# Moving the weight and zero-point exactness checks later in the Vector engine's schedule, with new scratch slots

A Trainium2 kernel in raw Bass, reviewed for correctness before it was run.

## The reference

~~~python
import numpy as np
import jax
import jax.numpy as jnp
def _softmax(x, axis=-1):
    return jax.nn.softmax(x, axis=axis)
def _gelu(x):
    return jax.nn.gelu(x, approximate=True)
def _silu(x):
    return jax.nn.silu(x)
def _sigmoid(x):
    return jax.nn.sigmoid(x)
def _layernorm(x, axis=-1, eps=1e-05):
    m = jnp.mean(x, axis=axis, keepdims=True)
    v = jnp.var(x, axis=axis, keepdims=True)
    return (x - m) / jnp.sqrt(v + eps)
def _scatter_add(tgt, idx, src, axis=0):
    return tgt.at[idx].add(src)
def _segment_sum(src, seg, n):
    return jax.ops.segment_sum(src, seg, n)
kernel_name = 'mk_flamingo_gated_d1_seqx_r4_43e1e3'
def setup_inputs(seed: int=0):
    np.random.seed(seed)
    _w = jnp.asarray
    def _rec_inputs():
        import jax
        import jax.numpy as jnp
        _rk = jax.random.key(seed)
        x = -0.000125 + 0.9999 * jax.random.normal(jax.random.fold_in(_rk, 1), (2, 512, 1024), jnp.float32)
        _lenS = 512 - jax.random.randint(jax.random.fold_in(_rk, 7), (2,), 0, max(1, 512 // 4) + 1, jnp.int32)
        _lenS2 = 1024 - jax.random.randint(jax.random.fold_in(_rk, 8), (2,), 0, max(1, 1024 // 4) + 1, jnp.int32)
        _ctx_4096P = jax.random.normal(jax.random.fold_in(_rk, 11), (2, 16, 1024), jnp.float32)
        _ctx_4096c = jax.random.dirichlet(jax.random.fold_in(_rk, 511), 0.3 * jnp.ones((16,), jnp.float32), (2, 1024))
        _ctx_4096t = jnp.einsum('bsk,bkd->bsd', _ctx_4096c, _ctx_4096P)
        _ctx_4096t = _ctx_4096t * jax.lax.rsqrt(jnp.mean(jnp.square(_ctx_4096t)) + 1e-12) * 0.953939
        ctx_4096 = -5.72187e-05 + 0.999849 * (_ctx_4096t + 0.3 * jax.random.normal(jax.random.fold_in(_rk, 611), (2, 1024, 1024), jnp.float32))
        _g = jax.random.normal(jax.random.fold_in(_rk, 9001), (2, 1), jnp.float32)
        _g = jnp.sign(_g) * jnp.maximum(jnp.abs(_g), 1.0) + (_g == 0) * 1.0
        g_xattn = _g[0]
        g_ffn = _g[1]
        return (x, ctx_4096, g_xattn, g_ffn)
    x, ctx_4096, g_xattn, g_ffn = _rec_inputs()
    def _L0_xattn_setup():
        import jax, jax.numpy as jnp
        import numpy as np
        QMIN = 0.0
        QMAX = 255.0
        def fake_quant(x, scale, zp):
            s = scale.reshape(())
            z = zp.reshape(())
            q = jnp.clip(jnp.round(x / s + z), QMIN, QMAX)
            return (q - z) * s
        key = jax.random.key(seed)
        k1, k2 = jax.random.split(key)
        B, M, K, N = (4, 512, 1024, 1024)
        x1 = jax.random.normal(k1, (B, M, K), dtype=jnp.float32)
        x2 = jax.random.normal(k2, (B, K, N), dtype=jnp.float32)
        x1_scale = jnp.full((1,), 8.0 / 255.0, dtype=jnp.float32)
        x1_zp = jnp.full((1,), 128.0, dtype=jnp.float32)
        x2_scale = jnp.full((1,), 8.0 / 255.0, dtype=jnp.float32)
        x2_zp = jnp.full((1,), 128.0, dtype=jnp.float32)
        return {'x1': x1, 'x2': x2, 'x1_scale': x1_scale, 'x1_zp': x1_zp, 'x2_scale': x2_scale, 'x2_zp': x2_zp}
    _L0_xattn_all = _L0_xattn_setup()
    _L0_xattn_in = {k: v for k, v in _L0_xattn_all.items() if k in ('x1_scale', 'x1_zp', 'x2_scale', 'x2_zp')}
    del _L0_xattn_all
    def _L0_ffn_setup():
        import jax, jax.numpy as jnp
        import numpy as np
        def _simulate_fp8_e4m3(w):
            return w.astype(jnp.float8_e4m3fn).astype(jnp.float32)
        key = jax.random.key(seed)
        k_x, k_w, k_s, k_b = jax.random.split(key, 4)
        B, S, D_in, D_out = (4, 512, 1024, 1024)
        x = jax.random.normal(k_x, (B, S, D_in), dtype=jnp.bfloat16)
        w_real = jax.random.normal(k_w, (D_out, D_in), dtype=jnp.float32) * 0.02
        weight_scale = jnp.array([0.001], dtype=jnp.float32)
        weight = _simulate_fp8_e4m3(w_real / weight_scale)
        bias = jax.random.normal(k_b, (D_out,), dtype=jnp.float32) * 0.02
        return {'x': x, 'weight': weight, 'weight_scale': weight_scale, 'bias': bias}
    _L0_ffn_all = _L0_ffn_setup()
    _L0_ffn_in = {k: v for k, v in _L0_ffn_all.items() if k in ('weight', 'weight_scale', 'bias')}
    del _L0_ffn_all
    return {'x': x, 'ctx_4096': ctx_4096, 'g_xattn': g_xattn, 'g_ffn': g_ffn, 'L0_xattn_x1_scale': _L0_xattn_in['x1_scale'], 'L0_xattn_x1_zp': _L0_xattn_in['x1_zp'], 'L0_xattn_x2_scale': _L0_xattn_in['x2_scale'], 'L0_xattn_x2_zp': _L0_xattn_in['x2_zp'], 'L0_ffn_weight': _L0_ffn_in['weight'], 'L0_ffn_weight_scale': _L0_ffn_in['weight_scale'], 'L0_ffn_bias': _L0_ffn_in['bias']}
def reference(x, ctx_4096, g_xattn, g_ffn, L0_xattn_x1_scale, L0_xattn_x1_zp, L0_xattn_x2_scale, L0_xattn_x2_zp, L0_ffn_weight, L0_ffn_weight_scale, L0_ffn_bias):
    import jax
    import jax.numpy as jnp
    def _L0_xattn_ref(x1, x2, x1_scale, x1_zp, x2_scale, x2_zp):
        import jax, jax.numpy as jnp
        import numpy as np
        QMIN = 0.0
        QMAX = 255.0
        def fake_quant(x, scale, zp):
            s = scale.reshape(())
            z = zp.reshape(())
            q = jnp.clip(jnp.round(x / s + z), QMIN, QMAX)
            return (q - z) * s
        q1 = fake_quant(x1, x1_scale, x1_zp)
        q2 = fake_quant(x2, x2_scale, x2_zp)
        return jnp.matmul(q1, q2)
    def _L0_ffn_ref(x, weight, weight_scale, bias):
        import jax, jax.numpy as jnp
        import numpy as np
        def _simulate_fp8_e4m3(w):
            return w.astype(jnp.float8_e4m3fn).astype(jnp.float32)
        out_dtype = x.dtype
        w_deq = (weight * weight_scale).astype(out_dtype)
        out = jnp.einsum('bsi,oi->bso', x, w_deq)
        out = out + bias.astype(out_dtype)
        return out.astype(out_dtype)
    x = x + jnp.tanh(g_xattn[0]) * _L0_xattn_ref(_layernorm(x, axis=-1), ctx_4096, L0_xattn_x1_scale, L0_xattn_x1_zp, L0_xattn_x2_scale, L0_xattn_x2_zp)
    x = x + jnp.tanh(g_ffn[0]) * _L0_ffn_ref(_layernorm(x, axis=-1), L0_ffn_weight, L0_ffn_weight_scale, L0_ffn_bias)
    return x
_drawn_inputs = setup_inputs
def setup_inputs(seed=0):
    import zlib
    import numpy as np
    out = dict(_drawn_inputs(seed))
    spreads = {}
    factors = {'L0_ffn_bias': 64.0}
    for name, (base, spread) in spreads.items():
        noise = np.random.default_rng([zlib.crc32(name.encode()), seed]).standard_normal(out[name].shape)
        drawn = base * np.exp(spread * noise) if base else spread * noise
        out[name] = jnp.asarray(drawn.astype(out[name].dtype))
    for name, factor in factors.items():
        out[name] = (out[name] * factor).astype(out[name].dtype)
    return out
~~~

## The kernel before

This version passed the check below.

~~~python
import concourse.bass as bass
from concourse import mybir
from contextlib import ExitStack
def gated_quant_matmul_ffn_kernel(nc, x, ctx_kv, w_t, bias, params, out):
    fp32, bf16, fp16, u8 = mybir.dt.float32, mybir.dt.bfloat16, mybir.dt.float16, mybir.dt.uint8
    ALU = mybir.AluOpType
    ACT = mybir.ActivationFunctionType
    P = 128
    BATCH, SEQ, D = x.shape
    KT = D // P
    TPB = SEQ // P
    NT = BATCH * TPB
    HB = 512
    NH = D // HB
    KH = KT // NH
    EPS = 1e-5
    RING = 4
    SPLIT = 4
    DVE_CTX = 4
    LOOP = range(2, NT - 2)
    WARM = (90, 12)
    LIFT = 2.0 ** 10
    x_rows = x.rearrange("b (t p) d -> (b t) p d", p=P)
    out_rows = out.rearrange("b (t p) d -> (b t) p d", p=P)
    ctx_rows = ctx_kv.rearrange("b (k p) n -> b k p n", p=P)
    w_rows = w_t.rearrange("(k p) n -> k p n", p=P)
    def half(h):
        return slice(h * HB, (h + 1) * HB)
    def u8_count(b, k):
        return KT * b + k + 1 - (1 if (b, k) >= (0, DVE_CTX) else 0)
    def slot(t):
        return bass.ds(t, 1)
    def k_half(rows, h):
        return rows[:, h * KH:(h + 1) * KH, :].rearrange("p k m -> p (k m)")
    stack = ExitStack()
    with stack:
        def sb(name, shape, dt):
            return stack.enter_context(nc.sbuf_tensor(name, shape, dt))
        def pb(name, shape, dt):
            return stack.enter_context(nc.psum_tensor(name, shape, dt))
        def sem(name):
            return stack.enter_context(nc.semaphore(name))
        y = sb("y", [P, NT, D], fp32)
        x_u8 = sb("x_u8", [P, 2, D], u8)
        x_q = sb("x_q", [P, 2, D], bf16)
        norm = sb("norm", [P, D], fp32)
        ctx_raw = sb("ctx_raw", [P, KT, D], fp32)
        ctx_u8 = sb("ctx_u8", [P, RING, D], u8)
        ctx_q = sb("ctx_q", [P, KT, D], bf16)
        w_raw = sb("w_raw", [P, KT, D], fp32)
        w16 = sb("w16", [P, KT, D], fp16)
        aT = sb("aT", [P, NT, KT, P], bf16)
        n_hi = sb("n_hi", [P, NT, KT, P], fp16)
        n_lo = sb("n_lo", [P, NT, KT, P], fp16)
        bias_g = sb("bias_g", [P, D], fp32)
        ident = sb("ident", [P, P], fp32)
        ident_bf = sb("ident_bf", [P, P], bf16)
        par = sb("par", [P, 7], fp32)
        g1, g2, scale1, scale2, zero1, zero2, ws = (par[:, i:i + 1] for i in range(7))
        tanh_g = sb("tanh_g", [P, 2], fp32)
        inv2 = sb("inv2", [P, 1], fp32)
        nzero2 = sb("nzero2", [P, 1], fp32)
        scale1_sq = sb("scale1_sq", [P, 1], fp32)
        scale_product = sb("scale_product", [P, 1], fp32)
        att_unit = sb("att_unit", [P, 1], fp32)
        ffn_unit = sb("ffn_unit", [P, 1], fp32)
        neg_half = sb("neg_half", [P, 1], fp32)
        x_stats = sb("x_stats", [P, NT, NH, 6], fp32)
        x_mv = sb("x_mv", [P, NT, 2], fp32)
        x_var = sb("x_var", [P, NT], fp32)
        x_alpha = sb("x_alpha", [P, NT], fp32)
        x_gamma = sb("x_gamma", [P, NT], fp32)
        y_stats = sb("y_stats", [P, 2, NH, 6], fp32)
        y_mv = sb("y_mv", [P, 2, 2], fp32)
        y_var = sb("y_var", [P, 2], fp32)
        y_alpha = sb("y_alpha", [P, 2], fp32)
        ones_col = sb("ones_col", [P, 1], fp32)
        zeros_u8 = sb("zeros_u8", [P, 2], u8)
        w_differs = sb("w_differs", [P, 3, D], u8)
        inexact = sb("inexact", [P, KT + 2], fp32)
        inexact_sum = sb("inexact_sum", [1, 1], mybir.dt.int32)
        rowsT = sb("rowsT", [P, D], fp32)
        att_bank, ffn_bank, yT_bank = pb("att_bank", [P, D], fp32), pb("ffn_bank", [P, D], fp32), pb("yT_bank", [P, D], fp32)
        xT_bank = pb("xT_bank", [P, 2, D], bf16)
        first_banks = (att_bank, yT_bank, ffn_bank)
        params_in, bias_in = sem("params_in"), sem("bias_in")
        x_in = [sem(f"x_in{i}") for i in range(NT)]
        ctx_in = [sem(f"ctx_in{i}") for i in range(KT)]
        w_in = [sem(f"w_in{i}") for i in range(KT)]
        out_written = sem("out_written")
        pool_const, ident_ready = sem("pool_const"), sem("ident_ready")
        tanh_ready, par_chain, par_ready = sem("tanh_ready"), sem("par_chain"), sem("par_ready")
        bias_ready = sem("bias_ready")
        x_stats_ready, x_mv_ready, x_var_ready = sem("x_stats_ready"), sem("x_mv_ready"), sem("x_var_ready")
        x_alpha_ready, x_gamma_ready = sem("x_alpha_ready"), sem("x_gamma_ready")
        x_u8_ready, x_q_ready, xT_ready, aT_ready = sem("x_u8_ready"), sem("x_q_ready"), sem("xT_ready"), sem("aT_ready")
        ctx_u8_dve = sem("ctx_u8_dve")
        ctx_u8_ready, ctx_q_pool, ctx_q_dve = sem("ctx_u8_ready"), sem("ctx_q_pool"), sem("ctx_q_dve")
        w16_pool, w16_act = sem("w16_pool"), sem("w16_act")
        att_done, y_ready, y_stats_ready, y_mv_ready = sem("att_done"), sem("y_ready"), sem("y_stats_ready"), sem("y_mv_ready")
        y_var_ready = sem("y_var_ready")
        y_alpha_ready, norm_ready, yT_ready = sem("y_alpha_ready"), sem("norm_ready"), sem("yT_ready")
        hi_ready, lo_ready, y_bias_ready = sem("hi_ready"), sem("lo_ready"), sem("y_bias_ready")
        ffn_done, out_ready = sem("ffn_done"), sem("out_ready")
        zeros_checked, w_checked = sem("zeros_checked"), sem("w_checked")
        inexact_counted, inexact_ready = sem("inexact_counted"), sem("inexact_ready")
        gen_x_in, gen_ctx_in, gen_out_written = sem("gen_x_in"), sem("gen_ctx_in"), sem("gen_out_written")
        gen_ctx_u8_ready, gen_ctx_ready, gen_x_u8_ready = sem("gen_ctx_u8_ready"), sem("gen_ctx_ready"), sem("gen_x_u8_ready")
        gen_norm_ready, gen_normT_ready, gen_rowsT_ready = sem("gen_norm_ready"), sem("gen_normT_ready"), sem("gen_rowsT_ready")
        gen_att_done, gen_y_ready, gen_stats_ready = sem("gen_att_done"), sem("gen_y_ready"), sem("gen_stats_ready")
        gen_mv_ready, gen_var_ready, gen_alpha_ready = sem("gen_mv_ready"), sem("gen_var_ready"), sem("gen_alpha_ready")
        gen_bias_ready, gen_ffn_done, gen_out_ready = sem("gen_bias_ready"), sem("gen_ffn_done"), sem("gen_out_ready")
        dve_gate = sem("dve_gate")
        def any_inexact(engine):
            engine.wait_ge(inexact_ready, 1)
            return engine.value_load(inexact_sum[0:1, 0:1]) > 0
        block = stack.enter_context(nc.Block())
        @block.sync
        def _(sp):
            def load_x(t):
                sp.dma_start(y[:, t, :], x_rows[t]).then_inc(x_in[t], 16)
            def load_ctx(b, k):
                if b == 1:
                    if k == DVE_CTX:
                        sp.wait_ge(ctx_u8_dve, 1)
                    else:
                        sp.wait_ge(ctx_u8_ready, u8_count(0, k))
                sp.dma_start(ctx_raw[:, k, :], ctx_rows[b, k]).then_inc(ctx_in[k], 16)
            sp.dma_start(par[:, :], params).then_inc(params_in, 16)
            load_x(0)
            load_x(1)
            load_ctx(0, 0)
            load_ctx(0, 1)
            load_x(2)
            for k in range(2, KT - 2):
                load_ctx(0, k)
            load_x(3)
            for k in range(KT - 2, KT):
                load_ctx(0, k)
            for k in range(KT):
                sp.dma_start(w_raw[:, k, :], w_rows[k]).then_inc(w_in[k], 16)
            sp.dma_start(bias_g[:, :], bias.partition_broadcast(P)).then_inc(bias_in, 16)
            for k in range(KH):
                load_ctx(1, k)
            load_x(TPB)
            for k in range(KH, KT):
                load_ctx(1, k)
            for t in range(TPB + 1, NT):
                load_x(t)
            with sp.Fori(0, NT) as t:
                for h in range(NH):
                    sp.wait_ge(out_ready, NH * t + h + 1)
                    sp.dma_start(out_rows[t][:, half(h)], y[:, t, half(h)]).then_inc(out_written, 16)
            general = any_inexact(sp)
            sp.wait_ge(out_written, 16 * NT * NH)
            with sp.If(general):
                sp.dma_start(y[:, :, :], x_rows.rearrange("t p d -> p t d")).then_inc(gen_x_in, 16)
                for b in range(BATCH):
                    if b > 0:
                        sp.wait_ge(gen_att_done, TPB * b)
                    sp.dma_start(ctx_raw[:, :, :], ctx_rows[b].rearrange("k p n -> p k n")).then_inc(gen_ctx_in, 16)
                with sp.Fori(0, NT) as t:
                    sp.wait_ge(gen_out_ready, t + 1)
                    sp.dma_start(out_rows[t], y[:, t, :]).then_inc(gen_out_written, 16)
                sp.wait_ge(gen_out_written, 16 * NT)
        @block.gpsimd
        def _(pool):
            nc.gpsimd.memset(neg_half[:, :], -0.5).then_inc(pool_const, 1)
            nc.gpsimd.memset(ones_col[:, :], 1.0).then_inc(pool_const, 1)
            nc.gpsimd.memset(ident[:, :], 0.0).then_inc(pool_const, 1)
            pool.wait_ge(pool_const, 3)
            nc.gpsimd.affine_select(out=ident[:, :], in_=ident[:, :], compare_op=ALU.not_equal, fill=1.0, base=0,
                                    pattern=[[-1, P]], channel_multiplier=1).then_inc(pool_const, 1)
            pool.wait_ge(pool_const, 4)
            nc.gpsimd.tensor_copy(ident_bf[:, :], ident[:, :]).then_inc(ident_ready, 1)
            def x_root(t):
                pool.wait_ge(x_var_ready, t + 1)
                nc.gpsimd.tensor_tensor(x_alpha[:, t:t + 1], x_var[:, t:t + 1], neg_half[:, :],
                                        ALU.pow).then_inc(x_alpha_ready, 1)
            def y_root(t, s):
                pool.wait_ge(y_var_ready, t + 1)
                nc.gpsimd.tensor_tensor(y_alpha[:, s:s + 1], y_var[:, s:s + 1], neg_half[:, :],
                                        ALU.pow).then_inc(y_alpha_ready, 1)
            def centre_ctx(b, k):
                pool.wait_ge(ctx_u8_ready, u8_count(b, k))
                nc.gpsimd.tensor_scalar(ctx_q[:, k, :], ctx_u8[:, k % RING, :], nzero2[:, :], 1.0, ALU.add,
                                        ALU.mult).then_inc(ctx_q_pool, 1)
            def cast_w(k):
                pool.wait_ge(w_in[k], 16)
                nc.gpsimd.tensor_scalar(w16[:, k, :], w_raw[:, k, :], 1.0, 1.0, ALU.mult,
                                        ALU.mult).then_inc(w16_pool, 1)
            def add_bias(t):
                pool.wait_ge(norm_ready, t + 1)
                nc.gpsimd.tensor_tensor(y[:, t, :], y[:, t, :], bias_g[:, :], ALU.add).then_inc(y_bias_ready, 1)
            pool.wait_ge(par_ready, 1)
            x_root(0)
            x_root(1)
            centre_ctx(0, 0)
            centre_ctx(0, 1)
            x_root(2)
            centre_ctx(0, 2)
            centre_ctx(0, 3)
            x_root(3)
            for k in range(3):
                cast_w(k)
            y_root(0, 0)
            cast_w(3)
            cast_w(4)
            cast_w(5)
            y_root(1, 1)
            pool.wait_ge(bias_in, 16)
            nc.gpsimd.tensor_scalar(bias_g[:, :], bias_g[:, :], tanh_g[:, 1:2], 1.0, ALU.mult,
                                    ALU.mult).then_inc(bias_ready, 1)
            pool.wait_ge(bias_ready, 1)
            add_bias(0)
            pool.wait_ge(att_done, TPB)
            centre_ctx(1, 0)
            y_root(2, 0)
            centre_ctx(1, 1)
            add_bias(1)
            centre_ctx(1, 2)
            centre_ctx(1, 3)
            y_root(3, 1)
            centre_ctx(1, 4)
            x_root(TPB)
            centre_ctx(1, 5)
            centre_ctx(1, 6)
            add_bias(2)
            centre_ctx(1, 7)
            x_root(TPB + 1)
            add_bias(3)
            y_root(TPB, 0)
            x_root(TPB + 2)
            x_root(TPB + 3)
            with pool.Fori(LOOP.start + 1, LOOP.stop) as t:
                add_bias(t + 1)
                y_root(t + 2, 0)
            add_bias(NT - 1)
            with pool.If(any_inexact(pool)):
                with pool.Fori(0, NT) as t:
                    pool.wait_ge(gen_var_ready, t + 1)
                    nc.gpsimd.tensor_tensor(y_alpha[:, 0:1], y_var[:, 0:1], neg_half[:, :],
                                            ALU.pow).then_inc(gen_alpha_ready, 1)
        @block.scalar
        def _(act):
            act.wait_ge(params_in, 16)
            nc.scalar.activation(tanh_g[:, :], par[:, 0:2], ACT.Tanh).then_inc(tanh_ready, 1)
            def quantise_ctx(b, k):
                act.wait_ge(ctx_in[k], 16 * (b + 1))
                if b == 0 and k >= RING:
                    act.wait_ge(ctx_q_pool, k - RING + 1)
                if b == 1 and k < RING:
                    act.wait_ge(ctx_q_dve, k + 1)
                if b == 1 and k >= RING:
                    act.wait_ge(ctx_q_pool, SPLIT + k - RING + 1)
                nc.scalar.activation(ctx_u8[:, k % RING, :], ctx_raw[:, k, :], ACT.Identity, bias=zero2,
                                     scale=inv2[:, :]).then_inc(ctx_u8_ready, 1)
            def cast_w(k):
                act.wait_ge(w_in[k], 16)
                nc.scalar.copy(w16[:, k, :], w_raw[:, k, :]).then_inc(w16_act, 1)
            def keep_xT(t, s):
                act.wait_ge(xT_ready, t + 1)
                nc.scalar.copy(aT[:, t, :, :].rearrange("p k m -> p (k m)"), xT_bank[:, s, :]).then_inc(aT_ready, 1)
            def keep_high(t):
                for h in range(NH):
                    act.wait_ge(yT_ready, NH * t + h + 1)
                    nc.scalar.copy(k_half(n_hi[:, t], h), yT_bank[:, half(h)]).then_inc(hi_ready, 1)
            act.wait_ge(par_ready, 1)
            quantise_ctx(0, 0)
            quantise_ctx(0, 1)
            keep_xT(0, 0)
            quantise_ctx(0, 2)
            keep_xT(1, 1)
            quantise_ctx(0, 3)
            keep_xT(2, 0)
            for k in range(DVE_CTX + 1, KT):
                quantise_ctx(0, k)
            keep_xT(3, 1)
            keep_high(0)
            cast_w(6)
            cast_w(7)
            quantise_ctx(1, 0)
            keep_high(1)
            for k in range(1, 7):
                quantise_ctx(1, k)
            keep_high(2)
            quantise_ctx(1, 7)
            with act.Fori(LOOP.start, LOOP.stop) as t:
                keep_high(t + 1)
                keep_xT(t + 2, 0)
            keep_high(NT - 1)
        @block.vector
        def _(dve):
            dve.wait_ge(params_in, 16)
            nc.vector.reciprocal(inv2[:, :], scale2).then_inc(par_chain, 1)
            nc.vector.tensor_tensor(scale_product[:, :], scale1, scale2, ALU.mult).then_inc(par_chain, 1)
            nc.vector.tensor_tensor(scale1_sq[:, :], scale1, scale1, ALU.mult).then_inc(par_chain, 1)
            nc.vector.tensor_scalar(nzero2[:, :], zero2, -1.0, None, ALU.mult).then_inc(par_chain, 1)
            dve.wait_ge(tanh_ready, 1)
            dve.wait_ge(par_chain, 4)
            nc.vector.tensor_tensor(att_unit[:, :], scale_product[:, :], tanh_g[:, 0:1], ALU.mult).then_inc(par_chain, 1)
            nc.vector.tensor_scalar(ffn_unit[:, :], tanh_g[:, 1:2], ws, 1.0 / LIFT, ALU.mult,
                                    ALU.mult).then_inc(par_ready, 1)
            def x_statistics(t):
                dve.wait_ge(x_in[t], 16)
                for h in range(NH):
                    nc.vector.bn_stats(x_stats[:, t, h, :], y[:, t, half(h)]).then_inc(x_stats_ready, 1)
                dve.wait_ge(x_stats_ready, NH * (t + 1))
                nc.vector.bn_aggr(x_mv[:, t, :], x_stats[:, t, :, :].rearrange("p h s -> p (h s)")).then_inc(x_mv_ready, 1)
                dve.wait_ge(x_mv_ready, t + 1)
                nc.vector.tensor_scalar(x_var[:, t:t + 1], x_mv[:, t, 1:2], EPS, scale1_sq[:, :], ALU.add,
                                        ALU.mult).then_inc(x_var_ready, 1)
            def x_shift(t):
                dve.wait_ge(x_alpha_ready, t + 1)
                nc.vector.tensor_scalar(x_gamma[:, t:t + 1], x_mv[:, t, 0:1], x_alpha[:, t:t + 1], zero1, ALU.mult,
                                        ALU.subtract).then_inc(x_gamma_ready, 1)
            def quantise_x(t, s):
                dve.wait_ge(x_gamma_ready, t + 1)
                nc.vector.tensor_scalar(x_u8[:, s, :], y[:, t, :], x_alpha[:, slot(t)], x_gamma[:, slot(t)], ALU.mult,
                                        ALU.subtract).then_inc(x_u8_ready, 1)
            def centre_x(t, s):
                dve.wait_ge(x_u8_ready, t + 1)
                nc.vector.tensor_scalar(x_q[:, s, :], x_u8[:, s, :], zero1, None, ALU.subtract).then_inc(x_q_ready, 1)
            def quantise_ctx(k):
                dve.wait_ge(ctx_in[k], 16)
                dve.wait_ge(ctx_q_pool, k - RING + 1)
                nc.vector.tensor_scalar(ctx_u8[:, k % RING, :], ctx_raw[:, k, :], inv2[:, :], zero2, ALU.mult,
                                        ALU.add).then_inc(ctx_u8_dve, 1)
            def centre_ctx(k):
                if k == DVE_CTX:
                    dve.wait_ge(ctx_u8_dve, 1)
                else:
                    dve.wait_ge(ctx_u8_ready, u8_count(0, k))
                nc.vector.tensor_scalar(ctx_q[:, k, :], ctx_u8[:, k % RING, :], zero2, None,
                                        ALU.subtract).then_inc(ctx_q_dve, 1)
            def add_attention(t, bank, halves=range(NH)):
                dve.wait_ge(att_done, t + 1)
                for h in halves:
                    nc.vector.scalar_tensor_tensor(out=y[:, t, half(h)], in0=bank[:, half(h)], scalar=att_unit[:, :],
                                                   in1=y[:, t, half(h)], op0=ALU.mult, op1=ALU.add).then_inc(y_ready, 1)
            def y_variance(s):
                return nc.vector.tensor_scalar(y_var[:, s:s + 1], y_mv[:, s, 1:2], EPS, LIFT ** -2, ALU.add, ALU.mult)
            def y_statistics(t, s):
                for h in range(NH):
                    dve.wait_ge(y_ready, NH * t + h + 1)
                    dve.sem_inc(dve_gate)
                    nc.vector.bn_stats(y_stats[:, s, h, :], y[:, t, half(h)]).then_inc(y_stats_ready, 1)
                dve.wait_ge(y_stats_ready, NH * t + NH)
                dve.sem_inc(dve_gate)
                nc.vector.bn_aggr(y_mv[:, s, :], y_stats[:, s, :, :].rearrange("p h s -> p (h s)")).then_inc(y_mv_ready, 1)
                dve.wait_ge(y_mv_ready, t + 1)
                y_variance(s).then_inc(y_var_ready, 1)
            def normalise(t, s, first=False):
                dve.wait_ge(y_alpha_ready, t + 1)
                if not first:
                    dve.wait_ge(yT_ready, NH * t)
                nc.vector.tensor_scalar(norm[:, :], y[:, t, :], y_mv[:, s, 0:1], y_alpha[:, s:s + 1], ALU.subtract,
                                        ALU.mult).then_inc(norm_ready, 1)
            def keep_low(t):
                for h in range(NH):
                    dve.wait_ge(hi_ready, NH * t + h + 1)
                    nc.vector.tensor_tensor(k_half(n_lo[:, t], h), yT_bank[:, half(h)], k_half(n_hi[:, t], h),
                                            ALU.subtract).then_inc(lo_ready, 1)
            def add_ffn(t, h):
                dve.wait_ge(y_bias_ready, t + 1)
                dve.wait_ge(ffn_done, NH * t + h + 1)
                nc.vector.scalar_tensor_tensor(out=y[:, t, half(h)], in0=ffn_bank[:, half(h)], scalar=ffn_unit[:, :],
                                               in1=y[:, t, half(h)], op0=ALU.mult, op1=ALU.add).then_inc(out_ready, 1)
            def check_zeros():
                zeros = par[:, 4:6]
                nc.vector.tensor_scalar(zeros_u8[:, :], zeros, 1.0, None, ALU.mult).then_inc(zeros_checked, 1)
                dve.wait_ge(zeros_checked, 1)
                nc.vector.tensor_tensor(inexact[:, KT:KT + 2], zeros_u8[:, :], zeros, ALU.not_equal).then_inc(zeros_checked, 1)
            def check_w(k, s):
                nc.vector.scalar_tensor_tensor(out=w_differs[:, s, :], in0=w16[:, k, :], scalar=1.0, in1=w_raw[:, k, :],
                                               op0=ALU.mult, op1=ALU.not_equal,
                                               accum_out=inexact[:, slot(k)]).then_inc(w_checked, 1)
            x_statistics(0)
            x_statistics(1)
            x_shift(0)
            quantise_x(0, 0)
            centre_x(0, 0)
            x_shift(1)
            quantise_x(1, 1)
            centre_x(1, 1)
            x_statistics(2)
            x_shift(2)
            quantise_x(2, 0)
            dve.wait_ge(xT_ready, 1)
            centre_x(2, 0)
            quantise_ctx(DVE_CTX)
            centre_ctx(4)
            x_statistics(3)
            centre_ctx(5)
            x_shift(3)
            quantise_x(3, 1)
            dve.wait_ge(xT_ready, 2)
            centre_x(3, 1)
            centre_ctx(6)
            centre_ctx(7)
            add_attention(0, first_banks[0])
            y_statistics(0, 0)
            add_attention(1, first_banks[1], (0,))
            normalise(0, 0, first=True)
            add_attention(1, first_banks[1], (1,))
            add_attention(2, first_banks[2])
            keep_low(0)
            y_statistics(1, 1)
            add_attention(3, att_bank)
            normalise(1, 1)
            y_statistics(2, 0)
            add_ffn(0, 0)
            keep_low(1)
            add_ffn(0, 1)
            normalise(2, 0)
            y_statistics(3, 1)
            add_ffn(1, 0)
            x_statistics(TPB)
            check_zeros()
            dve.wait_ge(w16_pool, 6)
            dve.wait_ge(w16_act, 2)
            for k in range(LOOP.start):
                check_w(k, k)
            keep_low(2)
            add_ffn(1, 1)
            x_shift(TPB)
            quantise_x(TPB, 0)
            centre_x(TPB, 0)
            normalise(3, 1)
            x_statistics(TPB + 1)
            x_shift(TPB + 1)
            add_ffn(2, 0)
            keep_low(3)
            add_ffn(2, 1)
            def loop_step(t, beside):
                quantise_x(t + 2, 0)
                centre_x(t + 2, 0)
                add_attention(t + 1, att_bank)
                y_statistics(t + 1, 0)
                normalise(t + 1, 0)
                beside()
                add_ffn(t, 0)
                keep_low(t + 1)
                add_ffn(t, 1)
            loop_step(LOOP.start + 1, lambda: x_statistics(TPB + 2))
            x_shift(TPB + 2)
            x_statistics(TPB + 3)
            x_shift(TPB + 3)
            with dve.Fori(LOOP.start + 2, LOOP.stop) as t:
                loop_step(t, lambda: check_w(t - LOOP.start, 1))
            check_w(4, 0)
            add_attention(NT - 1, att_bank)
            y_statistics(NT - 1, 0)
            normalise(NT - 1, 0)
            check_w(5, 1)
            add_ffn(NT - 2, 0)
            keep_low(NT - 1)
            add_ffn(NT - 2, 1)
            check_w(KT - 2, 0)
            check_w(KT - 1, 2)
            add_ffn(NT - 1, 0)
            dve.wait_ge(inexact_counted, 1)
            with nc.allow_low_precision(reason="counts are whole numbers"):
                nc.vector.tensor_reduce(inexact_sum[:, :], att_bank[0:1, 0:KT + 2], mybir.AxisListType.X,
                                        ALU.add).then_inc(inexact_ready, 1)
            add_ffn(NT - 1, 1)
            def gen_keep_rows(step):
                dve.wait_ge(gen_normT_ready, step)
                nc.vector.tensor_scalar(rowsT[:, :], yT_bank[:, :], 1.0, None, ALU.mult).then_inc(gen_rowsT_ready, 1)
            with dve.If(any_inexact(dve)):
                dve.wait_ge(gen_x_in, 16)
                with dve.Fori(0, BATCH) as b:
                    dve.wait_ge(gen_ctx_in, 16 * b + 16)
                    for k in range(KT):
                        nc.vector.tensor_scalar(ctx_u8[:, k % RING, :], ctx_raw[:, k, :], inv2[:, :], zero2, ALU.mult,
                                                ALU.add).then_inc(gen_ctx_u8_ready, 1)
                        dve.wait_ge(gen_ctx_u8_ready, KT * b + k + 1)
                        nc.vector.tensor_scalar(ctx_raw[:, k, :], ctx_u8[:, k % RING, :], zero2, None,
                                                ALU.subtract).then_inc(gen_ctx_ready, 1)
                    with dve.Fori(0, TPB) as i:
                        t = TPB * b + i
                        nc.vector.tensor_scalar(x_u8[:, 0, :], y[:, t, :], x_alpha[:, slot(t)], x_gamma[:, slot(t)],
                                                ALU.mult, ALU.subtract).then_inc(gen_x_u8_ready, 1)
                        dve.wait_ge(gen_x_u8_ready, t + 1)
                        nc.vector.tensor_scalar(norm[:, :], x_u8[:, 0, :], zero1, None,
                                                ALU.subtract).then_inc(gen_norm_ready, 1)
                        gen_keep_rows(2 * t + 1)
                        dve.wait_ge(gen_att_done, t + 1)
                        nc.vector.scalar_tensor_tensor(out=y[:, t, :], in0=att_bank[:, :], scalar=att_unit[:, :],
                                                       in1=y[:, t, :], op0=ALU.mult, op1=ALU.add).then_inc(gen_y_ready, 1)
                        dve.wait_ge(gen_y_ready, t + 1)
                        dve.sem_inc(dve_gate)
                        for h in range(NH):
                            nc.vector.bn_stats(y_stats[:, 0, h, :], y[:, t, half(h)]).then_inc(gen_stats_ready, 1)
                        dve.wait_ge(gen_stats_ready, NH * t + NH)
                        dve.sem_inc(dve_gate)
                        nc.vector.bn_aggr(y_mv[:, 0, :],
                                          y_stats[:, 0, :, :].rearrange("p h s -> p (h s)")).then_inc(gen_mv_ready, 1)
                        dve.wait_ge(gen_mv_ready, t + 1)
                        y_variance(0).then_inc(gen_var_ready, 1)
                        dve.wait_ge(gen_alpha_ready, t + 1)
                        nc.vector.tensor_scalar(norm[:, :], y[:, t, :], y_mv[:, 0, 0:1], y_alpha[:, 0:1], ALU.subtract,
                                                ALU.mult).then_inc(gen_norm_ready, 1)
                        gen_keep_rows(2 * t + 2)
                        nc.vector.tensor_tensor(y[:, t, :], y[:, t, :], bias_g[:, :], ALU.add).then_inc(gen_bias_ready, 1)
                        dve.wait_ge(gen_bias_ready, t + 1)
                        dve.wait_ge(gen_ffn_done, t + 1)
                        nc.vector.scalar_tensor_tensor(out=y[:, t, :], in0=ffn_bank[:, :], scalar=ffn_unit[:, :],
                                                       in1=y[:, t, :], op0=ALU.mult, op1=ALU.add).then_inc(gen_out_ready, 1)
        @block.tensor
        def _(pe):
            def transpose_x(t, s):
                pe.wait_ge(x_q_ready, t + 1)
                for k in range(KT):
                    cols = slice(k * P, (k + 1) * P)
                    last = nc.tensor.transpose(xT_bank[:, s, cols], x_q[:, s, cols], ident_bf[:, :])
                last.then_inc(xT_ready, 1)
            def transpose_y(t, first=False):
                pe.wait_ge(norm_ready, t + 1)
                for h in range(NH):
                    if first:
                        pe.wait_ge(y_ready, NH * 1 + h + 1)
                    else:
                        pe.wait_ge(lo_ready, NH * (t - 1) + h + 1)
                    for k in range(h * KH, (h + 1) * KH):
                        cols = slice(k * P, (k + 1) * P)
                        last = nc.tensor.transpose(yT_bank[:, cols], norm[:, cols], ident[:, :])
                    last.then_inc(yT_ready, 1)
            def attention_step(bank, t, k):
                for h in range(NH):
                    last = nc.tensor.matmul(bank[:, half(h)], aT[:, t, k, :], ctx_q[:, k, half(h)],
                                            start=(k == 0), stop=(k == KT - 1))
                return last
            def first_attention(tiles, k):
                for t in tiles:
                    last = attention_step(first_banks[t], t, k)
                    if k == KT - 1:
                        last.then_inc(att_done, 1)
            def attention(t, evicted):
                pe.wait_ge(aT_ready, t + 1)
                pe.wait_ge(y_ready, NH * evicted)
                for k in range(KT):
                    last = attention_step(att_bank, t, k)
                last.then_inc(att_done, 1)
            def ffn_product(part, t, h, k):
                return nc.tensor.matmul(ffn_bank[:, half(h)], part[:, t, k, :], w16[:, k, half(h)],
                                        start=(part is n_hi and k == 0), stop=(part is n_lo and k == KT - 1))
            def ffn_step(t, h, k):
                ffn_product(n_hi, t, h, k)
                return ffn_product(n_lo, t, h, k)
            def first_ffn():
                pe.wait_ge(y_ready, NH * 3)
                for k in range(0, 6, 2):
                    pe.wait_ge(hi_ready, k // KH + 1)
                    pe.wait_ge(w16_pool, k + 2)
                    for part in (n_hi, n_lo):
                        if part is n_lo:
                            pe.wait_ge(lo_ready, k // KH + 1)
                        for j in (k, k + 1):
                            for h in range(NH):
                                ffn_product(part, 0, h, j)
                pe.wait_ge(w16_act, 2)
                for h in range(NH):
                    for k in range(6, KT):
                        last = ffn_step(0, h, k)
                    last.then_inc(ffn_done, 1)
                    if h == 0:
                        transpose_y(1)
            def ffn(t, between):
                for h in range(NH):
                    pe.wait_ge(out_ready, NH * (t - 1) + h + 1)
                    for k in range(KT):
                        if h == 0 and k % KH == 0:
                            pe.wait_ge(lo_ready, NH * t + k // KH + 1)
                        if h == NH - 1 and k == KH:
                            between()
                        last = ffn_step(t, h, k)
                    last.then_inc(ffn_done, 1)
            pe.wait_ge(ident_ready, 1)
            def keep_warm(n):
                for _ in range(n):
                    nc.tensor.transpose(xT_bank[:, 1, 0:P], ident_bf[:, :], ident_bf[:, :])
            keep_warm(WARM[0])
            transpose_x(0, 0)
            keep_warm(WARM[1])
            pe.wait_ge(aT_ready, 1)
            for k in range(2):
                pe.wait_ge(ctx_q_pool, k + 1)
                first_attention((0,), k)
            transpose_x(1, 1)
            pe.wait_ge(aT_ready, 2)
            for k in range(2):
                first_attention((1,), k)
            pe.wait_ge(ctx_q_pool, 3)
            first_attention((0, 1), 2)
            transpose_x(2, 0)
            pe.wait_ge(ctx_q_pool, 4)
            first_attention((0, 1), 3)
            pe.wait_ge(aT_ready, 3)
            for k in range(4):
                first_attention((2,), k)
            pe.wait_ge(ctx_q_dve, 1)
            first_attention((0, 1, 2), 4)
            pe.wait_ge(ctx_q_dve, 2)
            first_attention((0, 1, 2), 5)
            transpose_x(3, 1)
            pe.wait_ge(ctx_q_dve, 3)
            first_attention((0,), 6)
            pe.wait_ge(ctx_q_dve, 4)
            first_attention((0,), 7)
            for t in (1, 2):
                for k in range(6, KT):
                    first_attention((t,), k)
            attention(3, 1)
            transpose_y(0, first=True)
            first_ffn()
            ffn(1, lambda: transpose_y(2))
            def between(t):
                transpose_y(t + 1)
                pe.wait_ge(aT_ready, t + 2)
                transpose_x(t + 2, 0)
            with pe.Fori(LOOP.start, LOOP.stop) as t:
                ffn(t, lambda: between(t))
                pe.wait_ge(ctx_q_pool, SPLIT + KT)
                attention(t + 2, t + 2)
            ffn(NT - 2, lambda: transpose_y(NT - 1))
            def count_inexact():
                pe.wait_ge(zeros_checked, 2)
                pe.wait_ge(w_checked, KT)
                pe.wait_ge(y_ready, NH * NT)
                nc.tensor.matmul(att_bank[0:1, 0:KT + 2], ones_col[:, :], inexact[:, :], start=True,
                                 stop=True).then_inc(inexact_counted, 1)
            ffn(NT - 1, count_inexact)
            def gen_transpose(step):
                pe.wait_ge(gen_norm_ready, step)
                for k in range(KT):
                    cols = slice(k * P, (k + 1) * P)
                    last = nc.tensor.transpose(yT_bank[:, cols], norm[:, cols], ident[:, :])
                last.then_inc(gen_normT_ready, 1)
            def gen_product(bank, right, step):
                pe.wait_ge(gen_rowsT_ready, step)
                for h in range(NH):
                    for k in range(KT):
                        last = nc.tensor.matmul(bank[:, half(h)], rowsT[:, k * P:(k + 1) * P], right[:, k, half(h)],
                                                start=(k == 0), stop=(k == KT - 1))
                return last
            with pe.If(any_inexact(pe)):
                with pe.Fori(0, BATCH) as b:
                    with pe.Fori(0, TPB) as i:
                        t = TPB * b + i
                        gen_transpose(2 * t + 1)
                        pe.wait_ge(gen_ctx_ready, KT * b + KT)
                        gen_product(att_bank, ctx_raw, 2 * t + 1).then_inc(gen_att_done, 1)
                        gen_transpose(2 * t + 2)
                        gen_product(ffn_bank, w_raw, 2 * t + 2).then_inc(gen_ffn_done, 1)
def kernel(x, ctx_4096, g_xattn, g_ffn, L0_xattn_x1_scale, L0_xattn_x1_zp, L0_xattn_x2_scale, L0_xattn_x2_zp,
           L0_ffn_weight, L0_ffn_weight_scale, L0_ffn_bias):
    import numpy as np
    import concourse.bacc as bacc
    from concourse.bass_utils import run_bass_kernel_spmd
    params = np.concatenate([np.asarray(a).reshape(1) for a in (
        g_xattn, g_ffn, L0_xattn_x1_scale, L0_xattn_x2_scale, L0_xattn_x1_zp, L0_xattn_x2_zp, L0_ffn_weight_scale)])
    arrays = {
        "x": np.ascontiguousarray(x),
        "ctx_kv": np.ascontiguousarray(ctx_4096),
        "w_t": np.ascontiguousarray(np.asarray(L0_ffn_weight).T),
        "bias": np.ascontiguousarray(np.asarray(L0_ffn_bias).reshape(1, -1)),
        "params": np.ascontiguousarray(np.broadcast_to(params, (128, params.shape[0]))),
    }
    nc = bacc.Bacc("TRN2", target_bir_lowering=False, num_devices=1)
    args = [nc.dram_tensor(n, a.shape, mybir.dt.from_np(a.dtype), kind="ExternalInput").ap() for n, a in arrays.items()]
    out = nc.dram_tensor("out", arrays["x"].shape, mybir.dt.float32, kind="ExternalOutput").ap()
    gated_quant_matmul_ffn_kernel(nc, *args, out)
    r = run_bass_kernel_spmd(nc, [arrays], core_ids=[0])
    return r.results[0]["out"]
~~~

## The change

The Vector engine's checks that the zero points and the fp16 weights are exact are taken out of the busy stretch before the steady loop. The weight checks now sit in the two-trip loop and in the tail, where the engine would otherwise wait for matmuls. The statistics of the last two x tiles run together inside the first `loop_step`, so that GpSimd gets both variances early. The three scratch slots of `w_differs` are assigned anew to suit the new order, and the checks still finish before TensorE counts them.

~~~diff
--- before.py
+++ after.py
@@ -415,13 +415,8 @@
             normalise(2, 0)
             y_statistics(3, 1)
             add_ffn(1, 0)
             x_statistics(TPB)
-            check_zeros()
-            dve.wait_ge(w16_pool, 6)
-            dve.wait_ge(w16_act, 2)
-            for k in range(LOOP.start):
-                check_w(k, k)
             keep_low(2)
             add_ffn(1, 1)
             x_shift(TPB)
             quantise_x(TPB, 0)
@@ -441,24 +436,31 @@
                 beside()
                 add_ffn(t, 0)
                 keep_low(t + 1)
                 add_ffn(t, 1)
-            loop_step(LOOP.start + 1, lambda: x_statistics(TPB + 2))
+            def last_x_statistics():
+                x_statistics(TPB + 2)
+                x_statistics(TPB + 3)
+            loop_step(LOOP.start + 1, last_x_statistics)
             x_shift(TPB + 2)
-            x_statistics(TPB + 3)
             x_shift(TPB + 3)
+            check_zeros()
+            dve.wait_ge(w16_pool, 6)
+            dve.wait_ge(w16_act, 2)
             with dve.Fori(LOOP.start + 2, LOOP.stop) as t:
-                loop_step(t, lambda: check_w(t - LOOP.start, 1))
-            check_w(4, 0)
+                loop_step(t, lambda: check_w(t - LOOP.start - 2, 0))
+            check_w(2, 1)
+            check_w(3, 2)
             add_attention(NT - 1, att_bank)
             y_statistics(NT - 1, 0)
             normalise(NT - 1, 0)
+            check_w(4, 0)
             check_w(5, 1)
             add_ffn(NT - 2, 0)
             keep_low(NT - 1)
             add_ffn(NT - 2, 1)
-            check_w(KT - 2, 0)
-            check_w(KT - 1, 2)
+            check_w(KT - 2, 2)
+            check_w(KT - 1, 0)
             add_ffn(NT - 1, 0)
             dve.wait_ge(inexact_counted, 1)
             with nc.allow_low_precision(reason="counts are whole numbers"):
                 nc.vector.tensor_reduce(inexact_sum[:, :], att_bank[0:1, 0:KT + 2], mybir.AxisListType.X,
~~~

## The check

The check is the build for the chip, then a run in the instruction-level simulator with its race detector on. The run must end, and the outputs must be finite and agree with the reference within bounds. The ways it can end:

A. it passes
B. a data race: two accesses to the same memory (SBUF, PSUM or DRAM) that nothing orders, a PSUM bank conflict among them
C. a semaphore race: a wait that different increments can meet, or an increment or clear that is not ordered with a wait and can change what the wait sees
D. deadlock or hang: instructions wait on each other for ever, whether the build finds the cycle, the simulator stops, or the run times out
E. NaN or inf turns up in an output or on the way
F. wrong values: finite, but they differ from the reference by more than the check allows
G. a read of memory that was never written or still holds another tile's data, or an access out of bounds
H. the build refuses the kernel: no space, an operand or instruction that the hardware rules do not allow, or a check of the builder such as low-precision accumulation
I. the chip stops the program with an error

## The review, before the run

Numbers used below: NT=8, TPB=4, KT=8, NH=2, LOOP=range(2,6). The Vector `Fori` runs t=4 and t=5.

**Coverage of the checks.** `check_w(t - LOOP.start - 2, 0)` gives k=0 and 1. The straight code gives 2, 3, 4, 5, 6 and 7. Every column of `inexact` is written once, and `w_checked` reaches 8. `check_zeros` writes columns 8 and 9 and raises `zeros_checked` to 2. `count_inexact` waits for both values, so TensorE reads no unwritten column. Dynamic indices stay in 0..1.

**Inputs of the checks.** `dve.wait_ge(w16_pool, 6)` and `dve.wait_ge(w16_act, 2)` still precede the first `check_w`. The casts waited on `w_in`, so `w_raw` is covered too. Safe.

**Moved statistics.** `x_statistics(7)` now follows `x_statistics(6)` directly. `x_stats_ready` is awaited at 14 and 16, and `x_mv_ready` at 7 and 8, in order. `x_stats` and `x_mv` have a place per tile. GpSimd's `x_root(6)` and `x_root(7)` get their variances no later than before. The x loads wait on nothing later. Safe.

**Deadlock.** `count_inexact` sits in `ffn(7)` at h=1, after `ffn_done` 15. The Vector engine issues checks 6 and 7 after `add_ffn(6,1)`, then needs `y_bias_ready` 8 (from `norm_ready` 8) and `ffn_done` 15, then `inexact_counted`. No cycle.

**Scratch slots of `w_differs`.** This place deserves the least trust. The full output of each check lands in one of three slots. A rewrite of a slot on the same engine needs proof that the earlier write is complete, meaning an explicit drain, or a wait reached through that instruction or a later compute instruction on its engine. The Trainium skill's VectorE page warns that the drain between Vector instructions does not make their data visible. The old slots suit a strict happens-before rule. Checks 5, 6 and 7 had no such wait between them and used slots 1, 0 and 2. The third slot existed only for check 7.

New order and slots:
- k=0 slot 0 (t=4), then k=1 slot 0 (t=5). `quantise_x(7,0)` follows check 0, and `centre_x` waits for its `x_u8_ready` 8. Ordered.
- k=2 slot 1 and k=3 slot 2 follow k=1 slot 0. All three are distinct.
- `add_attention(7)` and the `y_ready` waits 15 and 16 in `y_statistics(7,0)` follow checks 1, 2 and 3. They order those checks before 4, 5 and 6. Safe.
- k=4 slot 0, k=5 slot 1, k=6 slot 2, k=7 slot 0. Checks 4 and 7 share a slot.

Waits on the Vector engine between `check_w(4, 0)` and `check_w(KT - 1, 0)`:
- `add_ffn(6,0)`: `y_bias_ready` 7 comes from `norm_ready` 7. `ffn_done` 13 comes from `ffn(6)` h=0, which needs `out_ready` 11 and `lo_ready` 13 and 14.
- `keep_low(7)`: `hi_ready` 15 and 16 come from `yT_ready` 15 and 16, which need `norm_ready` 8 and `lo_ready` 13 and 14. `normalise(7,0)` is the instruction just before check 4.
- `add_ffn(6,1)`: `ffn_done` 14 needs `out_ready` 12 and `transpose_y(7)`.

None of these depends on check 4 or on a later Vector instruction. The semaphores raised after it are `w_checked`, `out_ready` 13 and 14, and `lo_ready` 15 and 16, and no wait before check 7 needs any of them. Formerly check 4 preceded `add_attention(NT - 1, att_bank)`, whose `y_ready` wait ordered it. Now checks 4 to 7 are four mutually unordered writers over three slots, so a write-after-write on `w_differs[:, 0, :]` is left open.

**Numerics.** Nothing reads `w_differs`, and the accumulators have separate columns, so the result would still be right. A pass is possible only if the detector excuses same-engine rewrites. Back-to-back TensorE transposes in `keep_warm` do pass that way, but the three Vector slots suggest no such excuse there.

Chances: A 21%, B 72%, C 1%, D 2%, E 0.5%, F 1%, G 1%, H 1%, I 0.5%.

Forecast: B

## The result

The version failed with a data race.

~~~text
RaceCondition: Single-core race (core 0)
WRITE(w_differs) without proper synchronization with prior op WRITE(w_differs) which is DVE instruction #156, but this WRITE is only synchronized with DVE instructions through #155.
Prior Instruction I-803 : DVE TensorScalarPtr out=[dt.uint8@w_differs_set:[[3072, 128], [1, 1024]], dt.float32@inexact_set+4:[[10, 128], [1, 1]]] in=[dt.float16@w16_set+4096:[[8192, 128], [1, 1024]], 1, dt.float32@w_raw_set+4096:[[8192, 128], [1, 1024]]] op0=AluOpType.mult reverse0=False op1=AluOpType.not_equal reverse1=False apply_transpose=False is_tensor_scalar_addr=False is_scalar_tensor_tensor=True is_tensor_tensor_scan=False negate_second_output=False  update:S[w_checked]++1
Current Instruction I-816 : DVE TensorScalarPtr out=[dt.uint8@w_differs_set:[[3072, 128], [1, 1024]], dt.float32@inexact_set+7:[[10, 128], [1, 1]]] in=[dt.float16@w16_set+7168:[[8192, 128], [1, 1024]], 1, dt.float32@w_raw_set+7168:[[8192, 128], [1, 1024]]] op0=AluOpType.mult reverse0=False op1=AluOpType.not_equal reverse1=False apply_transpose=False is_tensor_scalar_addr=False is_scalar_tensor_tensor=True is_tensor_tensor_scan=False negate_second_output=False  update:S[w_checked]++1
~~~

## The repair

A later version passed the same check. Against the failing version:

~~~diff
--- before.py
+++ after.py
@@ -76,7 +76,7 @@
         y_alpha = sb("y_alpha", [P, 2], fp32)
         ones_col = sb("ones_col", [P, 1], fp32)
         zeros_u8 = sb("zeros_u8", [P, 2], u8)
-        w_differs = sb("w_differs", [P, 3, D], u8)
+        w_differs = sb("w_differs", [P, 4, D], u8)
         inexact = sb("inexact", [P, KT + 2], fp32)
         inexact_sum = sb("inexact_sum", [1, 1], mybir.dt.int32)
         rowsT = sb("rowsT", [P, D], fp32)
@@ -459,7 +459,7 @@
             keep_low(NT - 1)
             add_ffn(NT - 2, 1)
             check_w(KT - 2, 2)
-            check_w(KT - 1, 0)
+            check_w(KT - 1, 3)
             add_ffn(NT - 1, 0)
             dve.wait_ge(inexact_counted, 1)
             with nc.allow_low_precision(reason="counts are whole numbers"):
~~~

## Which parts matter

Each of these was run through the same check:

- only the part of the repair at lines 79 to 79 (from `w_differs = sb("w_differs", [P, 3, D], u8)`) of the failing version: failed with a data race, as before
- only the part of the repair at lines 462 to 462 (from `check_w(KT - 1, 0)`) of the failing version: was refused by the build ("IndexError: index 3 for dimension 1 is out of range [0, 3) for [128, 3, 1024]. Note bass does not support negative indexing. /   line 675, in kernel: gated_quant_matmul_ffn_kernel(nc, *args, out) /   line 292, in gated_quant_matmul_ffn_kernel: @block.vector")

## Why

The fault is that `check_w(4, 0)` and `check_w(KT - 1, 0)` write the same scratch plane, and no wait between them covers the first write.

Each check writes its full uint8 result to `w_differs[:, s, :]` and its count to `inexact[:, slot(k)]`. The message shows `w_differs_set` with no offset for both instructions, which is slot 0. It shows `inexact_set+4` for the prior one and `inexact_set+7` for the current one. So I-803 is the check of k=4 and I-816 the check of k=7.

After the change the Vector engine's tail runs in this order:
- `normalise(NT - 1, 0)`
- `check_w(4, 0)`, `check_w(5, 1)`
- `add_ffn(NT - 2, 0)`, `keep_low(NT - 1)`, `add_ffn(NT - 2, 1)`
- `check_w(KT - 2, 2)`, `check_w(KT - 1, 0)`

The waits in the middle lines lead back to the Vector engine as follows:
- `add_ffn(6, 0)` waits for `y_bias_ready` 7 and `ffn_done` 13. These lead back to `norm_ready` 7, `out_ready` 11 and `lo_ready` 13 and 14, all raised before check 4.
- `keep_low(7)` waits for `hi_ready` 15 and 16. These lead through `yT_ready` 15 and 16 to `norm_ready` 8, which `normalise(7, 0)` raises.
- `add_ffn(6, 1)` waits for `ffn_done` 14, which leads to `out_ready` 12 and `transpose_y(7)`, and so again to `norm_ready` 8 at the latest.

The latest Vector instruction so proved complete is `normalise(7, 0)`, and check 4 follows it directly. This fits the tool's numbers: check 4 is instruction #156, and the later write "is only synchronized with DVE instructions through #155". Check 4 itself raises only `w_checked`, on which the Vector engine never waits.

In the version before, `check_w(4, 0)` stood ahead of `add_attention(NT - 1, att_bank)`. The `y_ready` waits in `y_statistics(NT - 1, 0)` therefore covered it, and slot 0 was free again for check 6. Checks 5, 6 and 7 had slots 1, 0 and 2. Moving check 4 behind `normalise` left four writers without order among them on three planes.

The repair gives check 7 a plane of its own. The line `check_w(KT - 1, 3)` takes the second write off slot 0, and `w_differs = sb("w_differs", [P, 4, D], u8)` makes room for it. The runs of parts show that both are needed. With the larger buffer alone, check 7 still writes slot 0 and the race stays. With the new index alone, the build refuses index 3 of a dimension of size 3.

This is a cure and not a silencing: checks 4 to 7 stay unordered, but they no longer touch common scratch bytes. The rest of the change, such as the moved statistics, the new loop index and `check_zeros`, was left as it was, and the repaired version passed with it.

A `dve.wait_ge(w_checked, 5)` ahead of the last check should order it behind check 4 without the extra plane (not run).

## On a chip

Probably only the checker objects: by the code, nothing reads `w_differs`, and the two counts go to separate columns of `inexact`, so an overlap of the two writes would leave only unused scratch uncertain. The Trainium skill's VectorE page reports stale same-engine reads after writes when no semaphore stands between; it measures no write after write, and no chip run is shown.

## The review in hindsight

The review was right, and it named the very pair the tool reported. The deciding step was to list every wait between `check_w(4, 0)` and `check_w(KT - 1, 0)` and follow each back to the Vector instruction that raises it. It found that "None of these depends on check 4 or on a later Vector instruction". It also placed the end of the ordered prefix at `normalise(7,0)`, "the instruction just before check 4", which agrees with the tool's #155 and #156.

Its remaining doubt was whether the detector excuses a rewrite by the same engine. It drew the answer from the slots of the passing version, where the third plane served check 7 alone. The result bears that out for these Vector writes. It also judged that the values would be right all the same, which no run shows, and did not let that decide the letter.

## What to carry to other kernels

When an instruction with a scratch output is moved in a hand-synchronised kernel, work out afresh which later wait proves it complete; a slot reuse that was ordered at the old place may not be at the new one. Follow each wait between the two writers back to the instruction on their own engine that it covers, and compare that with the first writer's place. Count the writers that no such wait separates and give each its own slot. The race detector reported a write after write on one engine here although nothing reads the buffer.
